# A change to a kernel

A Trainium2 kernel in raw Bass. Each change is traced through the code before it is run; then its result is given, and at the end why.

## The inputs

From the reference program:

~~~python
kernel_name = 'mk_flamingo_gated_d2_seqx_r8_0cca89'
~~~

The reference program's inputs, by name, type and shape:

~~~text
x: float32 [2, 512, 128]
ctx_1024: float32 [2, 32, 128]
mask_Bx1xSxS2_bk1: bool [2, 1, 512, 32]
g_xattn: float32 [2]
g_ffn: float32 [2]
L0_xattn_Wq: float32 [128, 128]
L0_xattn_bq: float32 [128]
L0_xattn_Wk: float32 [128, 128]
L0_xattn_bk: float32 [128]
L0_xattn_Wv: float32 [128, 128]
L0_xattn_bv: float32 [128]
L0_xattn_Wo: float32 [128, 128]
L0_xattn_bo: float32 [128]
L0_ffn_gamma1: float32 [128]
L0_ffn_Wq: float32 [128, 128]
L0_ffn_bq: float32 [128]
L0_ffn_Wdown: float32 [128, 64]
L0_ffn_bdown: float32 [64]
L0_ffn_Wup: float32 [64, 256]
L0_ffn_bup: float32 [256]
L0_ffn_Wo: float32 [128, 128]
L0_ffn_bo: float32 [128]
L0_ffn_gamma2: float32 [128]
L0_ffn_Wg: float32 [128, 8]
L0_ffn_bg: float32 [8]
L0_ffn_We: float32 [8, 128, 128]
L1_xattn_Wq: float32 [128, 128]
L1_xattn_bq: float32 [128]
L1_xattn_Wk: float32 [128, 128]
L1_xattn_bk: float32 [128]
L1_xattn_Wv: float32 [128, 128]
L1_xattn_bv: float32 [128]
L1_xattn_Wo: float32 [128, 128]
L1_xattn_bo: float32 [128]
L1_ffn_Wr: float32 [128, 64]
L1_ffn_br: float32 [64]
L1_ffn_Wup: float32 [64, 128, 32]
L1_ffn_bup: float32 [64, 32]
L1_ffn_Wgate: float32 [64, 128, 32]
L1_ffn_bgate: float32 [64, 32]
L1_ffn_Wdown: float32 [64, 32, 128]
L1_ffn_bdown: float32 [64, 128]
~~~

## The kernel

This version passes the check below. Parts that the changes do not touch are left out, as marked.

~~~python
from contextlib import ExitStack
import concourse.bass as bass
from concourse import mybir
ALU = mybir.AluOpType
ACT = mybir.ActivationFunctionType
AX = mybir.AxisListType
F32 = mybir.dt.float32
F32R = mybir.dt.float32r
U8 = mybir.dt.uint8
def at_least(eng, sem, value):
    if value > 0:
        eng.wait_ge(sem, value)
class Steps:
    def __init__(self, eng, sem):
        self.eng, self.sem, self.n = eng, sem, 0
    def mark(self, ins):
        ins.then_inc(self.sem, 1)
        self.n += 1
        return self.n
    def wait(self, n=None):
        self.eng.wait_ge(self.sem, self.n if n is None else n)
def gated_layers(nc, a, out):
    B, S, D = a["x"].shape
# ... lines 24 to 26 left out
    T = B * S
    P = 128
    NT = T // P
    TB = S // P
    L = a["L0_ffn_Wdown"].shape[1]
    E0 = a["L0_ffn_We"].shape[0]
    E1, _, EH = a["L1_ffn_Wup"].shape
    G = 64
    NG = T // G
    BUDGET = NG * 16
    NC = E1 * EH // P
# ... lines 38 to 41 left out
    SC = float(HD) ** -0.5
    HALF = T // 2
    GH = HALF // G
    assert P == D and B == 2 and HALF == S == 512 and 2 * E1 == P and H * C == 512
    with ExitStack() as ctx:
        def sb(name, shape, dt=F32):
            return ctx.enter_context(nc.sbuf_tensor(name, shape, dt))
        def bank(name):
            return ctx.enter_context(nc.psum_tensor(name, [P, 512], F32))
        def sem(name):
            return ctx.enter_context(nc.semaphore(name))
        def before(name, shape, dt=F32):
# ... lines 54 to 60 left out
        brow = sb("brow", [P, 8 * D + E0 + E1])
# ... lines 62 to 71 left out
        wr = sb("wr", [P, E1])
        w_up_gate = sb("w_up_gate", [P, 2, E1, EH])
        wup, wgate = w_up_gate[:, 0], w_up_gate[:, 1]
        wdn = sb("wdn", [P, NC, D])
        bdn = sb("bdn", [P, 2, D])
        bug_in = sb("bug_in", [2 * NC, P])
        bug = sb("bug", [P, 2, NC])
        ident = sb("ident", [P, P])
        row0 = sb("row0", [P, P])
        headmask = sb("headmask", [P, H])
        jmask = sb("jmask", [P, CH])
        eps = sb("eps", [P, 3])
        neg = sb("neg", [P, 1])
# ... lines 85 to 95 stand in the diff
        hg_high = sb("hg_high", [P, NC // 2, T])
        assert 2 * 2 * H * H * HD == NC // 2 * T
        hg_low = sb("hg_low", [P, NC // 2, T])
        early = hg_low[:, :, :].rearrange("p c t -> p (c t)")
        def hidden_values(c, b):
            return (hg_low, hg_high)[c // (NC // 2)][:, c % (NC // 2), b * HALF:(b + 1) * HALF]
        taken = [0]
        def shared(*dims):
            n = 1
            for d in dims:
                n *= d
            part = early[:, taken[0]:taken[0] + n]
# ... lines 108 to 110 left out
            return part.rearrange(f"p ({' '.join(names)}) -> p {' '.join(names)}", **dict(zip(names, dims)))
# ... lines 112 to 115 left out
        w_in = [shared(4, D) for _ in (0, 1)]
        kblk = [shared(B, H, C) for _ in (0, 1)]
# ... lines 118 to 156 left out
        grec = sb("grec", [P, NT])
        rmx = sb("rmx", [P, NT])
        rex = sb("rex", [P, 2, E1])
        rsum = sb("rsum", [P, NT])
        rrec = sb("rrec", [P, NT])
        rsc = sb("rsc", [P, TB, 2, E1])
        rT = sb("rT", [P, HALF])
        sorts = sb("sorts", [P, 2, HALF])
        sort = [sorts[:, i, :] for i in (0, 1)]
        gs = sb("gs", [P, GH])
# ... lines 167 to 173 stand in the diff
        cum = sb("cum", [P, HALF])
        eq = sb("eq", [P, HALF])
        fs = sb("fs", [P, HALF])
        silu = sb("silu", [P, 4, HALF])
        e = (e0, silu[:, 0:2, :])
        eT = (eT0, silu[:, 2:4, :])
        gsb = sb("gsb", [P, 3, HALF])
        FLAGS = 6
        larger = gsb[:, :, :].rearrange("p a t -> p (a t)").bitcast(mybir.dt.bfloat16).rearrange("p (k t) -> p k t", k=FLAGS)
        split_scores = sb("split_scores", [P, 2, HALF], F32R)
        fsr = sb("fsr", [P, 2, HALF], F32R)
        hgate = allgs[:, :].rearrange("p (e d) -> p e d", e=E0)
# ... lines 186 to 189 left out
        diag = fT[:, :].rearrange("p (c q) -> p c q", c=GH)
        res = allgs[:, :].rearrange("p (t d) -> p t d", t=NT)
        pTA, pTB, pS0, pS1, pE0, pE1, pO, pW = [bank(n) for n in ("pTA", "pTB", "pS0", "pS1", "pE0", "pE1", "pO", "pW")]
        pS, pE = (pS0, pS1), (pE0, pE1)
        BC = (pS0, pS1, pTA, pTB)
# ... lines 195 to 251 left out
        rT_done = sem("rT_done")
        den_ps = sem("den_ps")
        up_ps = sem("up_ps")
        gate_ps = sem("gate_ps")
        silu_done = sem("silu_done")
        hg_done = sem("hg_done")
        rT_low = sem("rT_low")
        compared = sem("compared")
        counted = sem("counted")
        mask_done = sem("mask_done")
# ... lines 262 to 267 stand in the diff
        h_done = sem("h_done")
        down_used = sem("down_used")
        res_done = sem("res_done")
        BO0, BOF, BO1, BV0, BV1, BQKV = (i * D for i in range(6))
        BG = BQKV + 3 * D
        BR = BG + E0
        ORDER = {
            "tensor": """
                AY0 SV0 AQ0 SU0+1 AY1 AS0 AQ1+1 AY2 AS1 SU2 AT0 AQ2 SU4 AV0 SU5 AY3 AS2 AO0 AT1 AP0 AQ3 AV1 AT2 AO1+1 AP1
# ... lines 277 to 309 left out
        SPARE = {(word[:2], int(word[2:])): int(n) for word, _, n in ORDER["tensor"] if n}
        ORDER = {engine: [(word[:2], int(word[2:])) for word, _, _ in words] for engine, words in ORDER.items()}
        IN_BANK = {"TA": "AY AQ BY CY CQ DY", "TB": "SU AO BO BT CO", "S": "AS BK CS DL",
                   "E": "AT BX BZ CT", "O": "AV BM CV", "W": "SV AP BP BL CP"}
        place, use, uses = {}, {}, {}
        for group, steps_in in IN_BANK.items():
            names = ("S0", "S1") if group == "S" else (group,)
            for k, step in enumerate(s for s in ORDER["tensor"] if s[0] in steps_in.split()):
# ... lines 318 to 322 left out
        bank_of = dict(score_bank, TA=pTA, TB=pTB, E=pE0, O=pO, W=pW)
        spare_values = ones[:, 0:256].bitcast(mybir.dt.bfloat16)
# ... lines 325 to 332 left out
        UNITS = [(c, b) for c in range(NC) for b in range(2)]
        SORT = []
        k = 2
        while k <= HALF:
# ... lines 337 to 342 left out
        MERGE = [(HALF, HALF // 2), (HALF, HALF // 4), (HALF, HALF // 8)]
        assert MERGE[-1][1] == G
        block = ctx.enter_context(nc.Block())
        @block.sync
        def _(sp):
# ... lines 348 to 378 left out
            for i, w in enumerate(("bup", "bgate")):
                sp.dma_start(bug_in[i * NC:(i + 1) * NC, :],
                             a["L1_ffn_" + w].rearrange("(c j) h -> c (j h)", j=EC)).then_inc(ld_bug, 16)
            for name, at, n in (("L0_ffn_bq", BQKV, D), ("L0_ffn_bo", BOF, D), ("L0_ffn_bg", BG, E0),
                                ("L1_xattn_bo", BO1, D), ("L1_ffn_br", BR, E1)):
                sp.dma_start(brow[0:1, at:at + n], row(name)).then_inc(ld_rows[2], 16)
# ... lines 385 to 391 left out
            for b in range(2):
                sp.dma_start(bdn[b * E1:(b + 1) * E1, b, :], a["L1_ffn_bdown"]).then_inc(ld_up, 16)
# ... lines 394 to 399 left out
        def _(pool):
            steps = Steps(pool, pool_steps)
            def mask_from(tile, value, *selects):
                steps.mark(nc.gpsimd.memset(tile, value))
                for op, fill, base, pattern, mult in selects:
                    steps.wait()
                    steps.mark(nc.gpsimd.affine_select(out=tile, in_=tile, compare_op=op, fill=fill, base=base,
                                                       pattern=pattern, channel_multiplier=mult))
            mask_from(ident[:, :], 0.0, (ALU.not_equal, 1.0, 0, [[-1, P]], 1))
            steps.wait()
            nc.gpsimd.memset(neg[:, :], -1e9).then_inc(consts, 1)
            mask_from(row0[:, :], 0.0, (ALU.not_equal, 1.0, 0, [[0, P]], 1))
            mask_from(jmask[:, :], 1.0, (ALU.is_ge, 0.0, 0, [[-C, CH]], 1),
                      (ALU.is_ge, 0.0, C - 1, [[C, CH]], -1))
            mask_from(headmask[:, :], 1.0, (ALU.is_ge, 0.0, 0, [[-HD, H]], 1),
                      (ALU.is_ge, 0.0, HD - 1, [[HD, H]], -1))
            steps.wait()
            nc.gpsimd.memset(ones[:, :], 1.0).then_inc(consts, 1)
            def block_keys(l):
                pool.wait_ge(kT_done[l], 1)
                for b in range(B):
                    nc.gpsimd.tensor_tensor(
                        kblk[l][:, b, :, :],
                        kT[l][:, b * C:(b + 1) * C].unsqueeze(1).to_broadcast([P, H, C]),
                        headmask[:, :].unsqueeze(2).to_broadcast([P, H, C]), ALU.mult).then_inc(kblk_done, 1)
            block_keys(0)
            mask_from(swap[:, :], 0.0, (ALU.not_equal, 1.0, E1, [[-1, P]], 1), (ALU.not_equal, 1.0, -E1, [[-1, P]], 1))
            mask_from(samehalf[:, :].rearrange("p (b e) -> p b e", b=2), 1.0,
                      (ALU.is_ge, 0.0, 0, [[-E1, 2], [0, E1]], 1), (ALU.is_ge, 0.0, E1 - 1, [[E1, 2], [0, E1]], -1))
            mask_from(low2high[:, :].rearrange("p (b e) -> p b e", b=2), 1.0,
                      (ALU.is_ge, 0.0, E1 - 1, [[0, 2], [0, E1]], -1), (ALU.is_ge, 0.0, -1, [[1, 2], [0, E1]], 0))
            mask_from(upto[:, :], 1.0, (ALU.is_ge, 0.0, 0, [[1, P]], -1))
            steps.wait()
# ... lines 433 to 441 stand in the diff
                pool.wait_ge(ld_ffn0, 16 * 10)
                nc.gpsimd.tensor_scalar(wqkv[:, 0:D], fq_in[:, :], gam[:, 0:1], None, ALU.mult).then_inc(scaled0, 1)
                nc.gpsimd.tensor_scalar(wg[:, :], wg[:, :], gam[:, 1:2], None, ALU.mult).then_inc(scaled0, 1)
                we2 = we[:, :, :].rearrange("p e f -> p (e f)")
                pool.wait_ge(tg_done, 1)
                nc.gpsimd.tensor_scalar(we2, we2, gam[:, 1:2], tg[:, 2:3], ALU.mult, ALU.mult).then_inc(scaled0, 1)
            def normalise_b(t):
                pool.wait_ge(rstd_done[1], t + 1)
                nc.gpsimd.tensor_scalar(yAB[:, t, :], x[:, t, :], mv[:, NT + t, 0:1], ustd[:, t:t + 1],
                                        ALU.subtract, ALU.mult).then_inc(yB_done, 1)
            def mul_qk(t):
# ... lines 453 to 456 left out
                nc.gpsimd.tensor_tensor(prod[:, t % 2, :].rearrange("p (h g d) -> p h g d", h=H, g=H),
                                        q.unsqueeze(2).to_broadcast([P, H, H, HD]),
                                        k.unsqueeze(1).to_broadcast([P, H, H, HD]), ALU.mult).then_inc(mulqk, 1)
            def mul_av(t):
# ... lines 461 to 464 left out
                nc.gpsimd.tensor_tensor(prov[:, t % 2, :].rearrange("p (h d g) -> p h d g", h=H, d=HD),
                                        w.unsqueeze(2).to_broadcast([P, H, HD, H]),
                                        v.unsqueeze(1).to_broadcast([P, H, HD, H]), ALU.mult).then_inc(mulav, 1)
            def normalise_c(t):
# ... lines 469 to 471 left out
                nc.gpsimd.tensor_scalar(yC[:, t % 2, :], x[:, t, :], mv[:, n, 0:1], rstd[:, n:n + 1],
                                        ALU.subtract, ALU.mult).then_inc(yC_done, 1)
            for step, t in ORDER["gpsimd"]:
                {"SC": scale_weights, "KB": lambda _: block_keys(1), "BN": normalise_b, "BQ": mul_qk, "BA": mul_av,
# ... lines 476 to 478 left out
            for part in range(2):
                steps.wait()
                ins = nc.gpsimd.affine_select(out=spread_of, in_=spread_of.bitcast(F32), compare_op=ALU.not_equal, fill=1.0,
                                              base=-E1 * part, pattern=[[-EC, NC], [-1, EC], [0, EH]], channel_multiplier=1)
                if part == 0:
# ... lines 484 to 486 left out
            nc.gpsimd.tensor_tensor(split_scores[:, 1, :], rT[:, :], split_scores[:, 0, :].bitcast(F32),
                                    ALU.subtract).then_inc(rT_low, 1)
            pool.wait_ge(mask_done, 1)
            pool.wait_ge(fs_done, 2)
            nc.gpsimd.tensor_tensor(fs[:, :], gt[:, :], rT[:, :], ALU.mult).then_inc(fs_whole, 1)
        @block.scalar
        def _(act):
# ... lines 494 to 496 left out
            for i, g in enumerate(("g_xattn", "g_ffn")):
# ... lines 498 to 502 left out
            for name, at in (("L0_xattn_bv", BV0), ("L0_xattn_bo", BO0)):
                act.dma_start(brow[0:1, at:at + D], a[name].rearrange("(a n) -> a n", a=1)).then_inc(ld_rows[0], 16)
# ... lines 505 to 507 left out
            def setup0():
                act.wait_ge(setup_ps, 3)
                nc.scalar.activation(wT[0][:, 0, :], pE[0][:, 0:D], ACT.Copy).then_inc(wT_done, 1)
                nc.scalar.activation(wT[0][:, 2:4, :].rearrange("p i n -> p (i n)"), pE[0][:, D:3 * D],
                                     ACT.Copy).then_inc(wT_done, 1)
# ... lines 513 to 515 left out
            def weights_ready(k):
                in_bank(act, "SU", k)
                if k == 0:
                    nc.scalar.activation(wT[1][:, 0:3, :].rearrange("p i n -> p (i n)"), pTB[:, P:P + 3 * D],
                                         ACT.Copy).then_inc(emptied["TB"], 1)
                elif k == 1:
                    steps.mark(nc.scalar.activation(wT[1][:, 3, :], pTB[:, P:2 * P], ACT.Copy))
                    act.wait_ge(ld_b[1], 32)
                    steps.mark(nc.scalar.mul(bqs[:, 1:2], bcol[:, 2:3], SC))
                    nc.scalar.activation(bug[:, :, :].rearrange("p i c -> p (i c)"), pTB[:, 2 * P:2 * P + 2 * NC],
                                         ACT.Copy).then_inc(emptied["TB"], 1)
                elif k == 2:
                    nc.scalar.activation(kT[1][:, :], pTB[:, P:P + B * C], ACT.Identity, bias=bcol[:, 3:4]).then_inc(kT_done[1], 1)
                    nc.scalar.activation(wdT[:, :], pTB[0:L, 2 * P:2 * P + D], ACT.Copy).then_inc(emptied["TB"], 1)
                elif k == 4:
                    kv = pTB[:, P:P + 2 * D].rearrange("p (g k d) -> p k g d", g=H, k=2)
                    steps.mark(nc.scalar.activation(wqkv[:, D:2 * D].rearrange("p (g d) -> p g d", g=H), kv[:, 0], ACT.Copy,
                                                    scale=gam[:, 0:1]))
                    nc.scalar.activation(wqkv[:, 2 * D:3 * D].rearrange("p (d g) -> p g d", g=H), kv[:, 1], ACT.Copy,
                                         scale=gam[:, 0:1]).then_inc(emptied["TB"], 1)
            def rstd_of(stage, t):
                n = stage * NT + t
                act.wait_ge(stats[stage], t + 1)
                logs = steps.mark(nc.scalar.activation(lnv[:, n:n + 1], mv[:, n, 1:2], ACT.Ln, bias=eps[:, 0:1]))
                steps.wait(logs)
                nc.scalar.activation(rstd[:, n:n + 1], lnv[:, n:n + 1], ACT.Exp, scale=-0.5).then_inc(rstd_done[stage], 1)
            def scales_b(t):
# ... lines 543 to 547 left out
                nc.scalar.activation(ustd[:, t:t + 1], lnu[:, t:t + 1], ACT.Exp, scale=-0.5).then_inc(rstd_done[1], 1)
# ... lines 549 to 551 left out
                nc.scalar.activation(ratio[:, t:t + 1], lnu[:, t:t + 1], ACT.Exp, bias=half_ln[:, t:t + 1],
                                     scale=0.5).then_inc(ratio_done, 1)
            def copy_yT(stage, t):
# ... lines 555 to 561 left out
                nc.scalar.activation(dst, pTA[:, 0:P], ACT.Copy).then_inc(emptied["TA"], 1)
            def copy_q(l, t):
                in_bank(act, ("AQ", "CQ")[l], t)
                in_bank(act, ("AS", "CS")[l], t - 2)
                nc.scalar.activation(qT[:, l, t % 2, :], pTA[:, 256:256 + P], ACT.Identity,
                                     bias=bqs[:, l:l + 1], scale=SC).then_inc(emptied["TA"], 1)
# ... lines 568 to 570 left out
            def copy_eT(l, t):
                in_bank(act, ("AT", "CT")[l], t)
                in_bank(act, ("AV", "CV")[l], t - 2)
                nc.scalar.activation(eT[l][:, t % 2, :], pE0[:, :], ACT.Copy).then_inc(emptied["E"], 1)
            def copy_oT(stage, t):
                in_bank(act, "ABC"[stage] + "O", t)
                in_bank(act, "ABC"[stage] + "P", t - 2)
                nc.scalar.activation(oT[:, stage, t % 2, :], pTB[:, 0:P], ACT.Copy).then_inc(emptied["TB"], 1)
            def copy_qkv(t):
                in_bank(act, "BK", t)
                at_least(act, mulav, t - 3)
                nc.scalar.activation(qkv[:, t % 4, :], score_bank[place["BK", t]][:, 0:3 * D],
                                     ACT.Copy).then_inc(emptied[place["BK", t]], 1)
            def head_exponentials(t):
# ... lines 585 to 587 left out
                nc.scalar.activation(eB[:, t % 2, :], sB[:, t % 2, :], ACT.Exp, scale=SC).then_inc(eB_done, 1)
            def normalise_h2(t):
                act.wait_ge(xp_copied, t + 1)
                steps.mark(nc.scalar.activation(sq[:, :], xp[:, t % 2, :], ACT.Square, accum_out=ssq[:, t:t + 1]))
                steps.wait()
                steps.mark(nc.scalar.activation(lns[:, t:t + 1], ssq[:, t:t + 1], ACT.Ln, bias=eps[:, 2:3], scale=1.0 / D))
                steps.wait()
                steps.mark(nc.scalar.activation(rms[:, t:t + 1], lns[:, t:t + 1], ACT.Exp, scale=-0.5))
                steps.wait()
                in_bank(act, "BT", t - 2)
                nc.scalar.activation(h2[:, t % 2, :], xp[:, t % 2, :], ACT.Copy, scale=rms[:, t:t + 1]).then_inc(h2_done, 1)
            def copy_h2T(t):
                in_bank(act, "BT", t)
                in_bank(act, "BL", t - 1)
                nc.scalar.activation(h2T[:, :], pTB[:, P:2 * P], ACT.Copy).then_inc(emptied["TB"], 1)
            def gate_exponentials(t):
                act.wait_ge(gmx_done, t + 1)
                nc.scalar.activation(gex[:, t % 2, :], pW[:, 256:256 + E0], ACT.Exp, bias=gmx[:, t:t + 1],
                                     accum_out=gsum[:, t:t + 1]).then_inc(emptied["W"], 1)
            def gate_inputs(half, t):
                read_out(act, "BL", t)
                in_bank(act, ("BX", "BZ")[half], t - 1)
                for k in range(half * E0 // 2, (half + 1) * E0 // 2):
                    ins = nc.scalar.activation(hgate[:, k, :], h2[:, t % 2, :], ACT.Copy, scale=gex[:, t % 2, k:k + 1])
                ins.then_inc(hgate_done[half], 1)
            def copy_hgT(half, t):
                in_bank(act, ("BX", "BZ")[half], t)
                in_bank(act, "BM", t - 1)
                nc.scalar.activation(hgateT[:, half * 512:(half + 1) * 512], pE0[:, :], ACT.Copy).then_inc(emptied["E"], 1)
            def router_exponentials(t):
                act.wait_ge(rmx_done, t + 1)
                at_least(act, rsc_done, t - 1)
                nc.scalar.activation(rex[:, t % 2, :], score_bank[place["DL", t]][:, 0:E1], ACT.Exp, bias=rmx[:, t:t + 1],
                                     accum_out=rsum[:, t:t + 1]).then_inc(emptied[place["DL", t]], 1)
            def rest_of_rstd(_):
# ... lines 623 to 634 left out
                 "BH": normalise_h2, "BT": copy_h2T, "BL": gate_exponentials,
                 "BF": lambda t: gate_inputs(0, t), "BG": lambda t: gate_inputs(1, t),
                 "BX": lambda t: copy_hgT(0, t), "BZ": lambda t: copy_hgT(1, t), "BM": lambda t: rstd_of(2, t),
                 "CY": lambda t: copy_yT(2, t), "CQ": lambda t: copy_q(1, t), "CS": lambda t: exponentials(1, t),
                 "CT": lambda t: copy_eT(1, t), "CO": lambda t: copy_oT(2, t), "CP": lambda t: rstd_of(3, t),
                 "DY": lambda t: copy_yT(3, t), "DL": router_exponentials}[step](t)
            act.wait_ge(rT_ps, 1)
            nc.scalar.activation(rT[:, :], pTB[:, :], ACT.Copy).then_inc(rT_done, 1)
            nc.scalar.activation(split_scores[:, 0, :], pTB[:, :], ACT.Copy).then_inc(rT_done, 1)
            for u, (c, b) in enumerate(UNITS):
# ... lines 645 to 653 stand in the diff
            transpose = nc.tensor.transpose
            def bias(dst, row):
                mm(dst, row0[:, :], row, start=True, stop=False)
            def values(l, b, dst):
                at = (BV0, BV1)[l]
                bias(dst, brow[:, at:at + D])
                return mm(dst, ctx4[:, b, :, :].rearrange("p j k -> p (j k)"), wT[l][:, 2, :], start=False, stop=True)
            pe.wait_ge(consts, 1)
            pe.wait_ge(ld_ctx, 16)
            transpose(pO[:, 0:B * C], ctx_in[:, :], ident[0:B * C, 0:B * C]).then_inc(setup_ps, 1)
            pe.wait_ge(ld_w[0][0], 16)
            transpose(pE1[:, 0:D], w_in[0][:, 1, :], ident[:, :]).then_inc(setup_ps, 1)
# ... lines 666 to 668 left out
            for k, i in enumerate((0, 2, 3)):
                m = transpose(pE0[:, k * D:(k + 1) * D], w_in[0][:, i, :], ident[:, :])
            m.then_inc(setup_ps, 1)
            mm(pTA[:, 0:B * C], wT[0][:, 1, :], ctxT[:, :]).then_inc(setup_ps, 1)
            def keep_busy(step, t):
                if (step, t) in SPARE:
                    bank_free(pe, step, t)
                    for _ in range(SPARE[step, t]):
                        mm(bank_of[place[step, t]][:, :], spare_values[:, 0:P], spare_values)
            def values0(_):
# ... lines 679 to 681 left out
                values(0, 0, pW[:, 0:D])
                values(0, 1, pW[:, D:2 * D]).then_inc(filled["W"], 1)
            def weights_ready(k):
                bank_free(pe, "SU", k)
                if k == 0:
                    pe.wait_ge(ld_w[1][0], 16)
                    pe.wait_ge(ld_w[1][1], 48)
                    for i in range(3):
                        m = transpose(pTB[:, P + i * D:P + (i + 1) * D], w_in[1][:, i, :], ident[:, :])
                elif k == 1:
                    pe.wait_ge(ld_bug, 32)
                    transpose(pTB[:, P:2 * P], w_in[1][:, 3, :], ident[:, :])
                    m = transpose(pTB[:, 2 * P:2 * P + 2 * NC], bug_in[:, :], ident[0:2 * NC, 0:2 * NC])
                elif k == 2:
                    read_out(pe, "SU", 0)
                    pe.wait_ge(ld_ffn0, 16 * 10)
                    mm(pTB[:, P:P + B * C], wT[1][:, 1, :], ctxT[:, :])
                    m = transpose(pTB[0:L, 2 * P:2 * P + D], fdown_in[:, :], ident[:, :])
                elif k == 3:
                    read_out(pe, "SU", 0)
                    pe.wait_ge(ld_rows[1], 16)
                    values(1, 0, pTB[:, P:P + D])
                    m = values(1, 1, pTB[:, P + D:P + 2 * D])
                elif k == 4:
                    read_out(pe, "SU", 2)
                    m = mm(pTB[:, P:P + 2 * D], wdT[:, :], fup_in[:, :])
                elif k == 5:
                    pe.wait_ge(ld_ffn0, 16 * 10)
                    m = mm(pTB[0:1, P:P + 2 * D], bdown_col[:, :], fup_in[:, :])
                m.then_inc(filled["TB"], 1)
            def transpose_y(stage, t):
# ... lines 713 to 717 left out
                transpose(pTA[:, 0:P], src, ident[:, :]).then_inc(filled["TA"], 1)
            def queries(l, t):
# ... lines 720 to 728 left out
                mm(pTA[:, 256:256 + P], wT[l][:, 0, :], yT[:, 2 * l, t % 2, :]).then_inc(filled["TA"], 1)
            def scores(l, t):
# ... lines 731 to 734 left out
                mm(score_bank[place[s + "S", t]][:, :], qT[:, l, t % 2, :],
                   kblk[l][:, b, :, :].rearrange("p h k -> p (h k)")).then_inc(filled[place[s + "S", t]], 1)
            def transpose_e(l, t):
# ... lines 738 to 741 left out
                for c in range(HC):
                    m = transpose(pE0[:, c * P:(c + 1) * P], e[l][:, t % 2, c * P:(c + 1) * P], ident[:, :])
                m.then_inc(filled["E"], 1)
            def attend(l, t):
# ... lines 746 to 751 left out
                for c in range(HC):
                    m = mm(pO[:, c * w9:(c + 1) * w9], eT[l][:, t % 2, c * P:(c + 1) * P],
                           vblk[l][:, b, c, :, :].rearrange("p j d -> p (j d)"))
                m.then_inc(filled["O"], 1)
            def transpose_o(stage, t):
# ... lines 757 to 761 left out
                transpose(pTB[:, 0:P], o[:, stage, t % 2, :], ident[:, :]).then_inc(filled["TB"], 1)
            def project_o(stage, t):
# ... lines 764 to 767 left out
                at = (BO0, BOF, BO1)[stage]
                w = (wT[0][:, 3, :], fo[:, :], wT[1][:, 3, :])[stage]
                bias(pW[:, 0:D], brow[:, at:at + D])
                read_out(pe, step + "O", t)
                mm(pW[:, 0:D], oT[:, stage, t % 2, :], w, start=False, stop=True).then_inc(filled["W"], 1)
            def heads_qkv(t):
                bank = score_bank[place["BK", t]]
# ... lines 775 to 778 left out
                bias(bank[:, 0:3 * D], brow[:, BQKV:BQKV + 3 * D])
# ... lines 780 to 783 left out
                mm(bank[:, 0:3 * D], yT[:, 1, t % 2, :], wqkv[:, :], start=False, stop=True).then_inc(filled[place["BK", t]], 1)
            def transpose_h2(t):
                pe.wait_ge(h2_done, t + 1)
                bank_free(pe, "BT", t)
                transpose(pTB[:, P:2 * P], h2[:, t % 2, :], ident[:, :]).then_inc(filled["TB"], 1)
            def gate_logits(t):
                bank_free(pe, "BL", t)
                bias(pW[:, 256:256 + E0], brow[:, BG:BG + E0])
                read_out(pe, "BT", t)
                mm(pW[:, 256:256 + E0], h2T[:, :], wg[:, :], start=False, stop=True).then_inc(filled["W"], 1)
            def transpose_gated(half, t):
                pe.wait_ge(hgate_done[half], t + 1)
                bank_free(pe, ("BX", "BZ")[half], t)
                for k in range(E0 // 2):
                    m = transpose(pE0[:, k * P:(k + 1) * P], hgate[:, half * E0 // 2 + k, :], ident[:, :])
                m.then_inc(filled["E"], 1)
            def experts(t):
# ... lines 801 to 803 left out
                for k in range(E0):
                    m = mm(pO[:, P:2 * P], hgateT[:, k * P:(k + 1) * P], we[:, k, :], start=k == 0, stop=k == E0 - 1)
                m.then_inc(filled["O"], 1)
            def router(t):
                bank = score_bank[place["DL", t]]
                bank_free(pe, "DL", t)
                bias(bank[:, 0:E1], brow[:, BR:BR + E1])
# ... lines 811 to 813 left out
                mm(bank[:, 0:E1], yTD[:, t * P:(t + 1) * P], wr[:, :], start=False, stop=True).then_inc(filled[place["DL", t]], 1)
# ... lines 815 to 827 left out
            def transpose_scores():
                pe.wait_ge(rsc_done, NT)
                for j in range(TB):
                    m = transpose(pTB[:, j * P:(j + 1) * P], rsc[:, j, :, :].rearrange("p b e -> p (b e)"), ident[:, :])
                m.then_inc(rT_ps, 1)
            def hidden_product(dst, c, which, b):
                weights = (wup, wgate)[which][:, c * EC:(c + 1) * EC, :].rearrange("p j h -> p (j h)")
                return mm(dst, weights, yTD[:, b * HALF:(b + 1) * HALF])
            pe.wait_ge(ld_up, 16 * 5)
            for name, count in uses.items():
                pe.wait_ge(emptied[name], count)
            pe.wait_ge(oB_done, NT)
            pe.wait_ge(xp_copied, NT)
            pe.wait_ge(xp_done, NT)
            for u, (c, b) in enumerate(UNITS):
                at_least(pe, silu_done, u - 1)
                hidden_product(pS[b][:, :], c, 0, b).then_inc(up_ps, 1)
                if u == 0:
# ... lines 846 to 856 stand in the diff
                for k in range(TB):
                    c = f // GH * TB + k
# ... lines 859 to 882 stand in the diff
                if c == 0:
                    pe.wait_ge(fs_done, 2 * (b + 1))
                mm(BC[u % 4][:, :], sel[:, c, :], fsr[:, b, :]).then_inc(bc_ps, 1)
            for u in range(4):
                spread(u)
            for u, (c, b) in enumerate(TAIL):
                if u + 4 < len(TAIL):
                    spread(u + 4)
                if u == 5:
                    pe.wait_ge(fs_whole, 1)
                    for j in range(TB):
                        m = mm(pO[:, 2 * j:2 * j + 2], fs[:, j * P:(j + 1) * P], halfcol[:, :])
                    m.then_inc(den_ps, 1)
                pe.wait_ge(h_done, u + 1)
                for j in range(TB):
                    tokens = slice(j * P, (j + 1) * P)
                    if c == NC - 1:
                        mm(pE[b][:, tokens], fs[:, tokens], bdn[:, b, :], start=False, stop=False)
                    m = mm(pE[b][:, tokens], hidden_values(c, b)[:, tokens], wdn[:, c, :],
# ... lines 902 to 904 left out
        def _(dve):
# ... lines 906 to 908 left out
            for k, val in enumerate((1e-5, 1e-11, 1e-6)):
                v.memset(eps[:, k:k + 1], val).then_inc(eps_set, 1)
            v.memset(bdn[E1:P, 0, :], 0.0).then_inc(bdn_zero, 1)
            v.memset(bdn[0:E1, 1, :], 0.0).then_inc(bdn_zero, 1)
            def masked_values(l, b, src):
                vv = src.rearrange("p (c j d) -> p c j d", c=HC, j=CH)
                v.tensor_copy(vblk[l][:, b, :, :, HD], jmask[:, :].unsqueeze(1).to_broadcast([P, HC, CH]))
                v.tensor_tensor(vblk[l][:, b, :, :, 0:HD], vv,
                                jmask[:, :].unsqueeze(1).unsqueeze(3).to_broadcast([P, HC, CH, HD]),
                                ALU.mult).then_inc(vblk_done, 1)
            def setup0():
                dve.wait_ge(setup_ps, 1)
                v.tensor_copy(ctxT[:, :], pO[:, 0:B * C]).then_inc(ctx_done, 1)
                v.tensor_copy(ctx4[:, :, :, :], pO[:, 0:B * C].rearrange("p (b k) -> p b k", b=B).unsqueeze(2)
                              .to_broadcast([P, B, CH, C])).then_inc(ctx_done, 1)
                dve.wait_ge(setup_ps, 2)
                v.tensor_copy(wT[0][:, 1, :], pE[1][:, 0:D]).then_inc(wk_done, 1)
            def weights_ready(k):
                in_bank(dve, "SU", k)
                if k == 3:
                    for b in range(B):
                        masked_values(1, b, pTB[:, P + b * D:P + (b + 1) * D])
                    dve.wait_ge(vblk_done, 4)
                    v.memset(scale3[:, 0, 0:1], 0.0).then_inc(emptied["TB"], 1)
                elif k == 5:
                    kvp = pTB[0:1, P:P + 2 * D].rearrange("p (g k d) -> p k g d", g=H, k=2)
                    kvb = bup_row[:, :].rearrange("p (g k d) -> p k g d", g=H, k=2)
                    dve.wait_ge(ld_ffn0, 16 * 10)
                    steps.mark(v.tensor_tensor(brow[0:1, BQKV + D:BQKV + 2 * D].rearrange("p (g d) -> p g d", g=H),
                                               kvp[:, 0], kvb[:, 0], ALU.add))
                    steps.wait()
                    v.tensor_tensor(brow[0:1, BQKV + 2 * D:BQKV + 3 * D].rearrange("p (d g) -> p g d", g=H),
                                    kvp[:, 1], kvb[:, 1], ALU.add).then_inc(emptied["TB"], 1)
            def values0(_):
                dve.wait_ge(consts, 2)
                in_bank(dve, "SV", 0)
                for b in range(B):
                    masked_values(0, b, pW[:, b * D:(b + 1) * D])
# ... lines 947 to 949 left out
            def statistics(stage, *tiles):
# ... lines 951 to 953 left out
                for k, t in enumerate(tiles):
                    steps.wait(first + k)
                    v.bn_aggr(mv[:, stage * NT + t, :], st6[:, stage * NT + t, :]).then_inc(stats[stage], 1)
            def normalise(stage, t):
# ... lines 958 to 962 left out
                v.tensor_scalar(dst, x[:, t, :], mv[:, n, 0:1], rstd[:, n:n + 1],
                                ALU.subtract, ALU.mult).then_inc((yA_done, None, None, yD_done)[stage], 1)
            def rest_of_statistics(_):
                dve.wait_ge(ld_x[1], 16)
                statistics(0, *range(TB, NT))
            def rest_of_normalise(_):
                for t in range(TB, NT):
                    normalise(0, t)
            def shifted_scores(l, t):
                s = "AC"[l]
                bank = place[s + "S", t]
                s3 = score_bank[bank][:, :].rearrange("p (h k) -> p h k", h=H)
                in_bank(dve, s + "S", t)
                if l == 1:
                    if t == 0:
                        dve.wait_ge(ld_mask, 16)
                    steps.mark(v.copy_predicated(s3, maskt[:, t, :].unsqueeze(1).to_broadcast([P, H, C]),
# ... lines 980 to 984 left out
                v.tensor_tensor(e[l][:, t % 2, :].rearrange("p (h k) -> p h k", h=H), s3,
                                mx[:, 2 * l, t % 2, :].unsqueeze(2).to_broadcast([P, H, C]),
                                ALU.subtract).then_inc(emptied[bank], 1)
            def attended(l, t):
# ... lines 989 to 999 left out
                v.tensor_tensor(o[:, stage, t % 2, :].rearrange("p (h d) -> p h d", h=H), o9[:, :, 0:HD],
                                rec[:, stage, t % 2, :].unsqueeze(2).to_broadcast([P, H, HD]),
                                ALU.mult).then_inc(emptied["O"], 1)
            def attention_added(l, t):
                s = "AC"[l]
                in_bank(dve, s + "P", t)
                v.scalar_tensor_tensor(out=x[:, t, :], in0=pW[:, 0:D], scalar=tg[:, l:l + 1], in1=x[:, t, :],
                                       op0=ALU.mult, op1=ALU.add).then_inc(emptied["W"], 1)
                read_out(dve, s + "P", t)
                statistics(2 * l + 1, t)
            def head_scores(t):
                dve.wait_ge(mulqk, t + 1)
                at_least(dve, sB_done, t)
                v.tensor_reduce(score_ps, prod[:, t % 2, :].rearrange("p (s d) -> p s d", d=HD),
                                AX.X, ALU.add).then_inc(redqk, 1)
# ... lines 1015 to 1022 left out
            def head_sums(t):
                dve.wait_ge(eB_done, t + 1)
                v.tensor_reduce(den[:, 1, t % 2, :], eB[:, t % 2, :].rearrange("p (h g) -> p h g", h=H),
                                AX.X, ALU.add).then_inc(sumB, 1)
# ... lines 1027 to 1029 left out
            def head_values(t):
                dve.wait_ge(mulav, t + 1)
                at_least(dve, oB_done, t)
                v.tensor_reduce(oraw, prov[:, t % 2, :].rearrange("p (s g) -> p s g", g=H),
                                AX.X, ALU.add).then_inc(redav, 1)
# ... lines 1035 to 1037 left out
                v.tensor_tensor(o[:, 1, t % 2, :].rearrange("p (h d) -> p h d", h=H),
                                oraw.rearrange("p (h d) -> p h d", h=H),
                                rec[:, 1, t % 2, :].unsqueeze(2).to_broadcast([P, H, HD]),
                                ALU.mult).then_inc(oB_done, 1)
            def heads_added(t):
# ... lines 1043 to 1047 left out
                v.scalar_tensor_tensor(out=xp_ps, in0=yAB[:, t, :], scalar=ratio[:, t:t + 1], in1=pW[:, 0:D],
                                       op0=ALU.mult, op1=ALU.add).then_inc(emptied["W"], 1)
# ... lines 1050 to 1052 left out
                v.scalar_tensor_tensor(out=x[:, t, :], in0=xp_ps, scalar=tg[:, 2:3], in1=x[:, t, :],
                                       op0=ALU.mult, op1=ALU.add).then_inc(xp_done, 1)
            def gate_maximum(t):
                in_bank(dve, "BL", t)
                v.tensor_reduce(gmx[:, t:t + 1], pW[:, 256:256 + E0], AX.X, ALU.max, negate=True).then_inc(gmx_done, 1)
            def experts_added(t):
# ... lines 1059 to 1063 left out
                v.scalar_tensor_tensor(out=x[:, t, :], in0=pO[:, P:2 * P], scalar=grec[:, t:t + 1], in1=x[:, t, :],
                                       op0=ALU.mult, op1=ALU.add).then_inc(emptied["O"], 1)
                read_out(dve, "BM", t)
                statistics(2, t)
            def router_maximum(t):
                in_bank(dve, "DL", t)
                v.tensor_reduce(rmx[:, t:t + 1], score_bank[place["DL", t]][:, 0:E1], AX.X, ALU.max,
                                negate=True).then_inc(rmx_done, 1)
            def router_scores(t):
# ... lines 1073 to 1075 left out
                v.tensor_scalar(rsc[:, t % TB, t // TB, :], rex[:, t % 2, :], rrec[:, t:t + 1], None,
                                ALU.mult).then_inc(rsc_done, 1)
# ... lines 1078 to 1082 left out
            v.tensor_scalar(kT[0][:, :], pTA[:, 0:B * C], bcol[:, 1:2], None, ALU.add).then_inc(kT_done[0], 1)
# ... lines 1084 to 1110 left out
            def hidden_units(first, last):
                for u in range(first, last):
                    c, b = UNITS[u]
                    dve.wait_ge(gate_ps, u + 1)
                    dve.wait_ge(silu_done, u + 1)
                    v.scalar_tensor_tensor(out=hidden_values(c, b), in0=pE[b][:, :], scalar=bug[:, 1, c:c + 1],
                                           in1=silu[:, u % 4, :], op0=ALU.add, op1=ALU.mult).then_inc(hg_done, 1)
            src = rT
            stage_no = 0
            units = 0
            for k, j in SORT:
# ... lines 1122 to 1124 left out
                due = max(0, min(len(UNITS), (stage_no - 2) * len(UNITS) // (len(SORT) - 2)))
# ... lines 1126 to 1128 left out
            lo, hi = slice(0, E1), slice(E1, P)
# ... lines 1130 to 1133 left out
            steps.mark(v.tensor_tensor(dst[lo, :], src[lo, :], other[lo, ::-1], ALU.max))
            steps.mark(v.tensor_tensor(dst[hi, :], src[hi, :], other[hi, ::-1], ALU.min))
            src = dst
            stage_no += 1
            steps.wait()
            for k, j in MERGE:
                exchange(src, sort[stage_no % 2], k, j)
                src = sort[stage_no % 2]
                stage_no += 1
                steps.wait()
# ... lines 1144 to 1158 stand in the diff
            dve.wait_ge(counted, 2 * GH)
            steps.mark(v.tensor_copy(count, pE0[:, 0:GH]))
            steps.wait()
# ... lines 1162 to 1200 stand in the diff
                of = slice(b * E1, (b + 1) * E1)
                for part in range(2):
                    v.tensor_tensor(fsr[part * E1:(part + 1) * E1, b, :], gt[of, :],
                                    split_scores[of, part, :].bitcast(F32), ALU.mult).then_inc(fs_done, 1)
            chosen_scores(0)
            dve.wait_ge(hg_done, len(UNITS))
            def results(b):
                dve.wait_ge(down_used, NC * (b + 1))
                for j in range(TB):
                    t = b * TB + j
                    v.scalar_tensor_tensor(out=res[:, t, :], in0=pE[b][:, j * P:(j + 1) * P],
                                           scalar=rden[:, b, j:j + 1], in1=x[:, t, :],
                                           op0=ALU.mult, op1=ALU.add).then_inc(res_done, 1)
            for u, (c, b) in enumerate(TAIL):
                dve.wait_ge(bc_ps, u + 1)
                part = hidden_values(c, b)
                v.tensor_tensor(part, BC[u % 4][:, :], part, ALU.mult).then_inc(h_done, 1)
                if u == 4:
                    chosen_scores(1)
                if u == 9:
                    dve.wait_ge(den_ps, 1)
                    steps.mark(v.tensor_scalar(rden[:, :, :], pO[:, 0:2 * TB].rearrange("p (j b) -> p b j", b=2),
                                               1e-6, None, ALU.add))
# ... lines 1224 to 1226 left out
                    steps.mark(v.tensor_scalar(rden[:, :, :], scale3[:, :, :], tg[:, 3:4], None, ALU.mult))
# ... lines 1228 to 1246 left out
~~~

## The check

Each version is built for the chip and then run in the instruction-level simulator with its race detector on. The run must end, and the outputs must be finite and agree with the reference within bounds. A version can fail by a data race, a semaphore race, a deadlock, NaN or inf, wrong values, a read of memory that it has not written, or a refusal by the build. The simulator fills memory that was never written with NaN and refuses most reads of bytes that still belong to an earlier tile.

## Change 1, to the kernel above

~~~diff
--- before.py
+++ after.py
@@ -85,11 +85,12 @@
         ones = sb("ones", [P, 512])
         swap = sb("swap", [P, P])
         pair = sb("pair", [P, P])
-        swap_high = sb("swap_high", [P, P])
+        pair_eq = sb("pair_eq", [P, P])
+        less = sb("less", [P, HALF])
         one_bf = sb("one_bf", [P, 1], mybir.dt.bfloat16)
-        samehalf = sb("samehalf", [P, P])
-        low2high = sb("low2high", [P, P])
-        upto = sb("upto", [P, P])
+        samehalf = sb("samehalf", [P, P], mybir.dt.bfloat16)
+        low2high = sb("low2high", [P, P], mybir.dt.bfloat16)
+        upto = sb("upto", [P, P], mybir.dt.bfloat16)
         sel = sb("sel", [P, NC, P], F32R)
         halfcol = sb("halfcol", [P, 2])
         products = before("products", [P, 2, 2, H * H * HD])
@@ -167,7 +168,7 @@
         gmin = sb("gmin", [P, GH])
         allgs = sb("allgs", [P, 2 * HALF])
         small = sb("small", [P, 16, GH])
-        lmax = sb("lmax", [1, 4])
+        tied = sb("tied", [P, 2, GH], mybir.dt.bfloat16)
         st2 = sb("st2", [P, 8])
         gt = sb("gt", [P, HALF])
         other = gt
@@ -262,6 +263,9 @@
         fs_whole = sem("fs_whole")
         pick_vec = sem("pick_vec")
         pick_ps = sem("pick_ps")
+        diag_done = sem("diag_done")
+        allgs_ps = sem("allgs_ps")
+        compared_thr = sem("compared_thr")
         allgs_done = sem("allgs_done")
         fs_done = sem("fs_done")
         bc_ps = sem("bc_ps")
@@ -433,9 +437,10 @@
             steps.mark(nc.gpsimd.tensor_tensor(upto[:, :], upto[:, :], samehalf[:, :], ALU.mult))
             steps.wait()
             steps.mark(nc.gpsimd.tensor_tensor(upto[:, :], upto[:, :], samehalf[:, :], ALU.subtract))
-            mask_from(pair[:, :], 0.0, (ALU.not_equal, 1.0, 0, [[-1, P]], 1), (ALU.not_equal, 1.0, E1, [[-1, P]], 1),
-                      (ALU.not_equal, 1.0, -E1, [[-1, P]], 1))
-            mask_from(swap_high[:, :], 0.0, (ALU.not_equal, 1.0, E1, [[-1, P]], 1))
+            mask_from(pair[:, :], 0.0, (ALU.not_equal, -0.5, 0, [[-1, P]], 1), (ALU.not_equal, -0.5, E1, [[-1, P]], 1),
+                      (ALU.not_equal, -0.5, -E1, [[-1, P]], 1))
+            mask_from(pair_eq[:, :], 0.0, (ALU.not_equal, -0.5, 0, [[-1, P]], 1), (ALU.not_equal, 0.5, E1, [[-1, P]], 1),
+                      (ALU.not_equal, -0.5, -E1, [[-1, P]], 1))
             nc.gpsimd.memset(one_bf[:, :], 1.0)
             mask_from(halfcol[:, :], 1.0, (ALU.is_ge, 0.0, 0, [[-E1, 2]], 1), (ALU.is_ge, 0.0, E1 - 1, [[E1, 2]], -1))
             def scale_weights(_):
@@ -645,9 +650,13 @@
                 act.wait_ge(up_ps, u + 1)
                 at_least(act, hg_done, u - 3)
                 nc.scalar.activation(silu[:, u % 4, :], pS[b][:, :], ACT.Silu, bias=bug[:, 0, c:c + 1]).then_inc(silu_done, 1)
-            for b in range(2):
-                act.wait_ge(pick_ps, b + 1)
-                nc.scalar.activation(allgs[:, b * HALF:(b + 1) * HALF], (pTA, pTB)[b][:, :], ACT.Copy).then_inc(allgs_done, 1)
+            for part, (at, n) in enumerate(((0, 256), (256, 256), (512, 512))):
+                act.wait_ge(allgs_ps, part + 1)
+                nc.scalar.activation(allgs[:, at:at + n], (pTA, pTB)[at // HALF][:, at % HALF:at % HALF + n],
+                                     ACT.Copy).then_inc(allgs_done, 1)
+            act.wait_ge(pick_vec, 4)
+            nc.scalar.activation(less[:, :], rT[:, :], ACT.Sign, bias=st2[:, 6:7], scale=-1.0,
+                                 accum_out=st2[:, 4:5]).then_inc(compared_thr, 1)
         @block.tensor
         def _(pe):
             mm = nc.tensor.matmul
@@ -846,11 +855,16 @@
                     transpose_scores()
                 at_least(pe, hg_done, u - 1)
                 hidden_product(pE[b][:, :], c, 1, b).then_inc(gate_ps, 1)
+            def keep_warm(n, columns=HALF):
+                for _ in range(n):
+                    mm(pS[0][:, 0:columns], spare_values[:, 0:P], spare_values[:, 0:columns])
+            pe.wait_ge(silu_done, len(UNITS))
+            keep_warm(30)
             pe.wait_ge(rT_done, 2)
             dg = diag.rearrange("p c q -> p (c q)")
-            for b in range(2):
-                pe.wait_ge(pick_vec, b + 1)
-                mm((pTA, pTB)[b][:, :], ones[:, 0:P], dg[:, b * HALF:(b + 1) * HALF]).then_inc(pick_ps, 1)
+            for part, (at, n) in enumerate(((0, 256), (256, 256), (512, 512))):
+                pe.wait_ge(diag_done, part + 1)
+                mm((pTA, pTB)[at // HALF][:, at % HALF:at % HALF + n], ones[:, 0:P], dg[:, at:at + n]).then_inc(allgs_ps, 1)
             pe.wait_ge(hg_done, len(UNITS))
             for f in range(2 * GH):
                 pe.wait_ge(compared, f + 1)
@@ -859,24 +873,29 @@
                     m = mm(pE0[:, c:c + 1], larger[:, f % FLAGS, k * P:(k + 1) * P], one_bf[:, :],
                            start=f == 0 and k == 0, stop=f == 2 * GH - 1 and k == TB - 1)
                 m.then_inc(counted, 1)
-            pe.wait_ge(pick_vec, 3)
-            transpose(pO[0:1, 0:P], st2[:, 0:1], ident[:, :]).then_inc(pick_ps, 1)
-            pe.wait_ge(pick_vec, 4)
-            mm(pO[:, 256:257], ones[0:1, 0:P], lmax[0:1, 0:1]).then_inc(pick_ps, 1)
-            pe.wait_ge(pick_vec, 5)
-            tie, incl = small[:, 2, :], small[:, 3, :]
+                keep_warm(1, 3 * P)
+            keep_warm(2)
+            pe.wait_ge(pick_vec, 1)
+            mm(pO[:, 0:P], ones[:, 0:P], eq[:, 0:P]).then_inc(pick_ps, 1)
+            keep_warm(2)
+            pe.wait_ge(pick_vec, 2)
+            tie, incl = tied[:, 0, :], tied[:, 1, :]
             mm(pW[:, 0:GH], upto[:, :], tie, start=True, stop=False)
             mm(pW[:, 0:GH], samehalf[:, :], incl, start=False, stop=False)
             mm(pW[:, 0:GH], low2high[:, :], incl[:, GH - 1:GH].to_broadcast([P, GH]), start=False, stop=True).then_inc(pick_ps, 1)
-            pe.wait_ge(pick_vec, 6)
-            mm(pO[:, 0:2], swap[:, :], st2[:, 2:4]).then_inc(pick_ps, 1)
-            pe.wait_ge(pick_vec, 7)
+            keep_warm(4)
+            pe.wait_ge(pick_vec, 3)
+            mm(pO[:, 256:258], swap[:, :], st2[:, 2:4]).then_inc(pick_ps, 1)
+            keep_warm(6)
+            pe.wait_ge(pick_vec, 5)
+            pe.wait_ge(compared_thr, 1)
             mm(pW[:, 0:1], pair[:, :], st2[:, 4:5], start=True, stop=False)
-            mm(pW[:, 0:1], swap_high[:, :], st2[:, 5:6], start=False, stop=True).then_inc(pick_ps, 1)
+            mm(pW[:, 0:1], pair_eq[:, :], st2[:, 5:6], start=False, stop=True).then_inc(pick_ps, 1)
+            keep_warm(15)
             pe.wait_ge(silu_done, len(UNITS))
             pe.wait_ge(hg_done, len(UNITS))
             pe.wait_ge(sel_done, 1)
-            pe.wait_ge(allgs_done, 2)
+            pe.wait_ge(allgs_done, 3)
             def spread(u):
                 c, b = TAIL[u]
                 at_least(pe, h_done, u - 3)
@@ -1144,15 +1163,16 @@
             groups = src[:, :].rearrange("p (c g) -> p c g", g=G)
             steps.mark(v.tensor_reduce(gs[:, :], groups, AX.X, ALU.add))
             steps.wait()
-            for b in range(2):
-                c = slice(b * TB, (b + 1) * TB)
-                v.tensor_tensor(diag[:, c, :], gs[:, c].unsqueeze(2).to_broadcast([P, TB, P]),
-                                ident[:, :].unsqueeze(1).to_broadcast([P, TB, P]), ALU.mult).then_inc(pick_vec, 1)
+            for c in (slice(0, 2), slice(2, 4), slice(4, 8)):
+                n = c.stop - c.start
+                v.tensor_tensor(diag[:, c, :], gs[:, c].unsqueeze(2).to_broadcast([P, n, P]),
+                                ident[:, :].unsqueeze(1).to_broadcast([P, n, P]), ALU.mult).then_inc(diag_done, 1)
             steps.mark(v.tensor_reduce(gmin[:, :], groups, AX.X, ALU.min))
-            count, cand, tie, incl, key, unpicked, gsel = (small[:, k, :] for k in range(7))
+            count, cand, key, unpicked, gsel = (small[:, k, :] for k in range(5))
+            tie, incl = tied[:, 0, :], tied[:, 1, :]
             for f in range(2 * GH):
                 b, c = divmod(f, GH)
-                dve.wait_ge(allgs_done, b + 1)
+                dve.wait_ge(allgs_done, b + 2)
                 at_least(dve, counted, f - FLAGS + 1)
                 v.tensor_scalar(larger[:, f % FLAGS, :], allgs[:, b * HALF:(b + 1) * HALF], gs[:, c:c + 1], None,
                                 ALU.is_lt).then_inc(compared, 1)
@@ -1162,39 +1182,42 @@
             steps.mark(v.scalar_tensor_tensor(out=cand, in0=count, scalar=float(BUDGET), in1=count,
                                               op0=ALU.is_lt, op1=ALU.mult))
             steps.wait()
-            v.tensor_reduce(st2[:, 0:1], cand, AX.X, ALU.max).then_inc(pick_vec, 1)
+            steps.mark(v.tensor_reduce(st2[:, 0:1], cand, AX.X, ALU.max))
+            steps.wait()
+            v.tensor_scalar(eq[:, 0:P], ident[:, :], st2[:, 0:1], None, ALU.mult).then_inc(pick_vec, 1)
+            dve.wait_ge(pick_ps, 1)
+            steps.mark(v.tensor_reduce(st2[:, 1:2], pO[:, 0:P], AX.X, ALU.max))
+            steps.wait()
+            steps.mark(v.tensor_scalar(tie, count, st2[:, 1:2], None, ALU.is_equal))
+            steps.wait()
+            v.tensor_tensor_scan(incl, ones[:, 0:GH], tie, 0.0, ALU.mult, ALU.add).then_inc(pick_vec, 1)
+            dve.wait_ge(pick_ps, 2)
+            steps.mark(v.scalar_tensor_tensor(out=key, in0=pW[:, 0:GH], scalar=-1.0, in1=tie, op0=ALU.add, op1=ALU.mult))
+            steps.wait()
+            steps.mark(v.tensor_tensor(key, key, count, ALU.add))
+            steps.wait()
+            steps.mark(v.tensor_scalar(unpicked, key, float(BUDGET), None, ALU.is_ge, ALU.add, accum_out=st2[:, 3:4]))
+            steps.wait()
+            steps.mark(v.scalar_tensor_tensor(out=gsel, in0=unpicked, scalar=2.0, in1=gmin[:, :], op0=ALU.mult, op1=ALU.max))
+            steps.wait()
+            v.tensor_reduce(st2[:, 2:3], gsel, AX.X, ALU.min).then_inc(pick_vec, 1)
             dve.wait_ge(pick_ps, 3)
-            v.tensor_reduce(lmax[0:1, 0:1], pO[0:1, 0:P], AX.X, ALU.max).then_inc(pick_vec, 1)
+            thr, room, need = st2[:, 6:7], st2[:, 7:8], st2[:, 1:2]
+            v.tensor_tensor(thr, pO[:, 256:257], st2[:, 2:3], ALU.min).then_inc(pick_vec, 1)
+            dve.wait_ge(pick_vec, 4)
+            v.tensor_scalar(eq[:, :], rT[:, :], thr, None, ALU.is_equal, ALU.add, accum_out=st2[:, 5:6]).then_inc(pick_vec, 1)
+            steps.mark(v.tensor_scalar(room, pO[:, 257:258], st2[:, 3:4], -float(G), ALU.add, ALU.mult))
+            dve.wait_ge(pick_vec, 5)
+            steps.mark(v.tensor_tensor_scan(cum[:, :], ones[:, :], eq[:, :], -float(NG * G) + HALF, ALU.mult, ALU.add))
             dve.wait_ge(pick_ps, 4)
-            steps.mark(v.tensor_scalar(tie, count, pO[:, 256:257], None, ALU.is_equal))
-            steps.wait()
-            v.tensor_tensor_scan(incl, ones[:, 0:GH], tie, 0.0, ALU.mult, ALU.add).then_inc(pick_vec, 1)
-            dve.wait_ge(pick_ps, 5)
-            steps.mark(v.scalar_tensor_tensor(out=key, in0=pW[:, 0:GH], scalar=-1.0, in1=tie, op0=ALU.add, op1=ALU.mult))
-            steps.wait()
-            steps.mark(v.tensor_tensor(key, key, count, ALU.add))
-            steps.wait()
-            steps.mark(v.tensor_scalar(unpicked, key, float(BUDGET), None, ALU.is_ge, ALU.add, accum_out=st2[:, 3:4]))
-            steps.wait()
-            steps.mark(v.scalar_tensor_tensor(out=gsel, in0=unpicked, scalar=2.0, in1=gmin[:, :], op0=ALU.mult, op1=ALU.max))
-            steps.wait()
-            v.tensor_reduce(st2[:, 2:3], gsel, AX.X, ALU.min).then_inc(pick_vec, 1)
-            dve.wait_ge(pick_ps, 6)
-            thr, room, need = st2[:, 6:7], st2[:, 7:8], st2[:, 1:2]
-            steps.mark(v.tensor_tensor(thr, pO[:, 0:1], st2[:, 2:3], ALU.min))
-            steps.mark(v.tensor_scalar(room, pO[:, 1:2], st2[:, 3:4], -float(G), ALU.add, ALU.mult))
-            steps.wait()
-            steps.mark(v.tensor_scalar(eq[:, :], rT[:, :], thr, None, ALU.is_equal, ALU.add, accum_out=st2[:, 5:6]))
-            v.tensor_scalar(gt[:, :], rT[:, :], thr, None, ALU.is_gt, ALU.add, accum_out=st2[:, 4:5]).then_inc(pick_vec, 1)
-            steps.wait()
-            steps.mark(v.tensor_tensor_scan(cum[:, :], ones[:, :], eq[:, :], -float(NG * G), ALU.mult, ALU.add))
-            dve.wait_ge(pick_ps, 7)
             steps.mark(v.tensor_tensor(need, room, pW[:, 0:1], ALU.subtract))
             steps.wait()
             steps.mark(v.scalar_tensor_tensor(out=eq[:, :], in0=cum[:, :], scalar=need, in1=eq[:, :],
                                               op0=ALU.is_le, op1=ALU.mult))
             steps.wait()
-            v.tensor_tensor(gt[:, :], gt[:, :], eq[:, :], ALU.add).then_inc(mask_done, 1)
+            dve.wait_ge(compared_thr, 1)
+            v.scalar_tensor_tensor(out=gt[:, :], in0=less[:, :], scalar=-1.0, in1=eq[:, :], op0=ALU.mult,
+                                   op1=ALU.max).then_inc(mask_done, 1)
             dve.wait_ge(mask_done, 1)
             dve.wait_ge(rT_low, 1)
             def chosen_scores(b):
~~~

### Trace

1. The diff by hunk.
   - Tiles: `swap_high` becomes `pair_eq`, and `less` [P, 512] is new. `samehalf`, `low2high` and `upto` become bf16.
   - `lmax` becomes `tied`, a bf16 [P, 2, GH] tile with GH = 8.
   - Semaphores `diag_done`, `allgs_ps` and `compared_thr` are added.
   - Pool: `pair` holds -0.5, and `pair_eq` holds -0.5 and +0.5.
   - Scalar: `allgs` is copied in three parts (256, 256, 512 columns) from pTA, pTA and pTB. A Sign pass then writes `less` and `st2[:, 4:5]`.
   - Tensor: `keep_warm` writes pS0, the broadcast of `diag` is split in three, and the group maximum goes through pO[:, 0:128]. `pick_ps` now counts to 4.
   - Vector: `diag` is built in three pieces, the maximum, threshold and room are reworked, and the mask comes from `less`. `pick_vec` counts to 5.

2. Tiles and Pool masks. Does bf16 lose anything? The `samehalf` and `low2high` entries are 0 or 1, and `upto` ends in {-1, 0}. `tie` is 0 or 1 and `incl` is at most 8. All are exact in bf16, and the three pW matmuls have bf16 on both sides. The new tiles add about 2 KiB per partition, while the bf16 tiles give back 768 bytes. The total cannot be formed because declarations are left out.

3. `keep_warm` on pS0. The last readers are the Silu passes, and `pe.wait_ge(silu_done, len(UNITS))` stands before `keep_warm(30)`. The next user is `spread(0)` into BC[0] = pS0, on the same engine, and Vector reads it only after `bc_ps`. This bank is quiet.

4. Three-part broadcast. Tensor runs:
   - part 0: `diag_done` 1, matmul into pTA[:, 0:256], `allgs_ps` = 1;
   - part 1: `diag_done` 2, matmul into pTA[:, 256:512], `allgs_ps` = 2;
   - part 2: `diag_done` 3, matmul into pTB[:, 0:512], `allgs_ps` = 3.

   Scalar runs: `act.wait_ge(allgs_ps, 1)` and read pTA[:, 0:256]; wait 2 and read pTA[:, 256:512]; wait 3 and read pTB.

5. What orders Scalar's first read against Tensor's second write? Part 1's matmul waits only on `diag_done` 2. That comes from Vector's second `tensor_tensor`, which waits on nothing from Scalar. `allgs_done` is waited on by Vector, before `larger`, and by Tensor only much later (`pe.wait_ge(allgs_done, 3)`). So Scalar's read of columns 0 to 255 and Tensor's write of columns 256 to 511 are unordered.

6. Disjoint columns do not help. pTA is [P, 512] fp32, which is one 2 KiB bank on all four quadrants. The Trainium skill's PSUM page says a Tensor write and a Scalar read in one bank and quadrant collide even at disjoint columns. The guard has to be by bank, not by address.

   Do the two overlap in time? Vector's second `diag` piece covers 2 × 128 elements and was issued straight after the first. It therefore finishes at about the time Tensor finishes part 0. Tensor then starts part 1 just as Scalar, released by `allgs_ps` 1, starts its read. Before the change each bank got one matmul and one later read, so this pattern is new.

7. Vector's waits on `allgs`. For f = 0, b = 0, it waits for `allgs_done` 2, so both pTA parts have landed. For f = 8, b = 1, it waits for 3. The last trip, f = 15, also waits for 3. Only Scalar increments this semaphore, in order, so the counts fit.

8. The maximum. `eq[:, 0:P]` is `ident` times `st2[:, 0:1]`. `ones` transposed times that puts every partition's value in each row of pO[:, 0:128], and Vector reduces after `pick_ps` 1. Reuse of `eq` later comes after `pick_ps` 1, so Tensor has finished reading it. The matmul into pO[:, 256:258] waits for `pick_vec` 3, after Vector's read of pO. pW is rewritten after `pick_vec` 5, after `key` has been read. These close.

9. Count algebra. Sign(thr - rT) sums to A = less - greater per row. Over both halves greater = 512 - 0.5·E - 0.5·A, with E the number of equals. `pair` gives -0.5·A.

   `pair_eq` gives low rows -0.5·E and high rows -0.5·E_high + 0.5·E_low, which is -0.5·E + E_low. The missing 512 is carried by `-float(NG * G) + HALF` in the scan's start. The mask is max(-sign, picked ties): greater gives 1, less gives max(-1, 0) = 0, and equal gives the tie bit. The values are right.

10. Threshold chain on Vector. `thr` increments `pick_vec` to 4 and is waited on. `eq` increments it to 5. Then `room` is written under `steps.mark`, 5 is waited for, the scan is marked, and `dve.wait_ge(pick_ps, 4)` follows. Next is `v.tensor_tensor(need, room, pW[:, 0:1], ALU.subtract)`.

    Which wait covers `room`? `pick_ps` 4 hangs on `pick_vec` 5 and `compared_thr`, both upstream of or beside `room`. No `steps.wait()` stands between the write and the read; the removed text had one after `room`. So a read-after-write on `st2[:, 7:8]` has no semaphore.

11. How serious is that? The Trainium skill's VectorE page says the DRAIN does not make a same-engine read-after-write safe, though one intervening instruction did remove the stale read in measurement. The 512-column scan sits between them, so the value would probably be right. The semaphore order is still absent, and a detector that goes by semaphores can report it.

12. Deadlock check. Tensor's wait for `compared_thr` needs Scalar, which needs `pick_vec` 4, which needs `pick_ps` 3, which precedes that wait on Tensor. Scalar's `allgs` copies need only `allgs_ps`. Vector's waits on `pick_ps` go 1, 2, 3, 4, matching four increments. No cycle appears.

13. Weighing. Values and counts hold, and no hang shows. The first fault met is the pTA bank: Tensor's second 256-column matmul against Scalar's read of the first 256 columns, unordered and close in time. The unguarded `room` read comes later and is of the same class. The forecast is a race, most likely reported as the PSUM bank conflict on pTA; a pass would need the detector to go by address and to accept Vector's queue order.

Verdict before the run: it fails with a data race (chance of passing: 17 in 100).

### Result

The version failed with a data race.

~~~text
PsumBankConflict: PSUM bank conflict (core 0): Activation READ(pTA) and the earlier PE WRITE(pTA) both use PSUM bank 0, partitions 0-31, and nothing orders them: the earlier instruction is PE instruction #671 and engine Activation is only synchronized with PE instructions through #670.
Prior Instruction I-2456 :  PE Matmult wait:S[diag_done]>=2 out=[dt.float32@pTA_set+256:[[512, 128], [1, 256]]] in=[dt.float32@fT_set+256:[[1024, 128], [1, 256]], dt.float32@ones_set:[[512, 128], [1, 128]]] start_tensor_calc=True stop_tensor_calc=True tile_size=(128, 128) tile_position=(0, 0)  update:S[allgs_ps]++1
Current Instruction I-1172 : ACT Activation wait:S[allgs_ps]>=1 out=[dt.float32@allgs_set:[[1024, 128], [1, 256]]] in=[dt.float32@pTA_set:[[512, 128], [1, 256]], 0, 1, 0] func=ActivationFunctionType.Copy  update:S[allgs_done]++1
~~~

## Trying a fix

Steps 5 and 6 found it: PE #671, the `diag_done` 2 matmul into pTA+256, meets Activation's read of pTA, ordered only through #670. Part 1 needs another idle bank; `pS1` qualifies after the `silu_done` wait. Step 10's unguarded `room` needs a `steps.wait()`.

~~~diff
--- before.py
+++ after.py
@@ -653,5 +653,5 @@
             for part, (at, n) in enumerate(((0, 256), (256, 256), (512, 512))):
                 act.wait_ge(allgs_ps, part + 1)
-                nc.scalar.activation(allgs[:, at:at + n], (pTA, pTB)[at // HALF][:, at % HALF:at % HALF + n],
+                nc.scalar.activation(allgs[:, at:at + n], (pTA, pS1, pTB)[part][:, at % HALF:at % HALF + n],
                                      ACT.Copy).then_inc(allgs_done, 1)
             act.wait_ge(pick_vec, 4)
@@ -865,5 +865,5 @@
             for part, (at, n) in enumerate(((0, 256), (256, 256), (512, 512))):
                 pe.wait_ge(diag_done, part + 1)
-                mm((pTA, pTB)[at // HALF][:, at % HALF:at % HALF + n], ones[:, 0:P], dg[:, at:at + n]).then_inc(allgs_ps, 1)
+                mm((pTA, pS1, pTB)[part][:, at % HALF:at % HALF + n], ones[:, 0:P], dg[:, at:at + n]).then_inc(allgs_ps, 1)
             pe.wait_ge(hg_done, len(UNITS))
             for f in range(2 * GH):
@@ -1211,4 +1211,5 @@
             steps.mark(v.tensor_tensor_scan(cum[:, :], ones[:, :], eq[:, :], -float(NG * G) + HALF, ALU.mult, ALU.add))
             dve.wait_ge(pick_ps, 4)
+            steps.wait()
             steps.mark(v.tensor_tensor(need, room, pW[:, 0:1], ALU.subtract))
             steps.wait()
~~~

Each part now has its own bank, so no copy meets a later part's write. `pS1` is idle: the Silu passes have ended, `keep_warm` writes only `pS0`, and `spread(1)` follows `allgs_done` 3. The added wait covers `room` and the scan, both already issued, so it cannot block. No semaphore count or space changes. The remaining risk is a hidden fault in the reworked mask, in its values or in an order that rests on left-out lines. Chance of passing: 84 in 100.

The patched version passed the check.

The run confirms the patched version passes; it was not run on a chip. The patch cures the fault: each part's copy reads a bank that no later part writes, and the three-part broadcast stays. It gives up the freedom of the `room` write and the scan to be unfinished when `need` is issued, and takes `pS1` for one part. The `steps.wait()` hunk was not tested alone, so the run does not show that the check required it.

## Why change 1 failed

The rule comes from the message and the Trainium skill's PSUM page: two engines must be kept apart by bank and quadrant, not by address. Before the change pTA took one matmul of 512 columns, and its copy waited for that matmul.

A run on a chip can go wrong when the two accesses overlap: the PSUM page measured an error (status 1004) and mostly wrong data for colliding readers. Whether they overlap in time here was not measured.

The trace in hindsight. The forecast was right, and by the reported cause. Steps 5 and 6 decided it. Step 2's new space, about 2 KiB against 768 bytes given back, recounts correctly. Step 10's second suspicion, `room` read with no semaphore, is not settled: the first run stopped earlier, and the patched version adds `steps.wait()` before `need`, so it lacks that gap. Step 6's overlap in time is an estimate. Step 2 left the space total open because of left-out declarations; no build refusal is reported.

To carry over. When one matmul into a PSUM bank is split so that another engine can read the first part early, check that the later matmul waits for that read or goes to another bank; disjoint columns do not separate them.
